# A change to a kernel

A Trainium2 kernel in Tile. Each change is traced through the code before it is run; then its result is given, and at the end why.

## The inputs

The reference program's inputs, by name, type and shape:

~~~text
x: float32 [3125, 256]
src: int32 [53125]
dst: int32 [53125]
edge_weight: float32 [53125]
L0_gnn_W0: float32 [128, 256]
L0_gnn_b0: float32 [128]
L0_gnn_W1: float32 [128, 128]
L0_gnn_b1: float32 [128]
L0_mix_wq: float32 [256, 256]
L0_mix_wk: float32 [256, 256]
L0_mix_wv: float32 [256, 256]
L0_mix_wo: float32 [256, 256]
L0_mix_bo: float32 [256]
L0_mix_ln_k_g: float32 [64]
L0_mix_ln_k_b: float32 [64]
L0_mix_ln_v_g: float32 [64]
L0_mix_ln_v_b: float32 [64]
L0_ffn_gate_w: float32 [256, 8]
L0_ffn_gate_b: float32 [8]
L0_ffn_w1: float32 [8, 256, 1024]
L0_ffn_b1: float32 [8, 1024]
L0_ffn_w2: float32 [8, 1024, 256]
L0_ffn_b2: float32 [8, 256]
~~~

## The kernel

This version passes the check below.

~~~python
from contextlib import ExitStack
import concourse.bass as bass
import concourse.tile as tile
from concourse import mybir
from concourse.masks import make_identity
from concourse._compat import with_exitstack
FP = mybir.dt.float32
BF = mybir.dt.bfloat16
I32 = mybir.dt.int32
AF = mybir.ActivationFunctionType
ALU = mybir.AluOpType
AX = mybir.AxisListType
PSUM = bass.MemoryType.PSUM
P = 128
N = 3125
D = 256
HD = 128
NE = 53125
NT = 25
NP = NT * P
LAST = N - (NT - 1) * P
SW = 512
STRIPS = [(s * SW, min(SW, NP - s * SW)) for s in range((NP + SW - 1) // SW)]
EL = 125
EK = NE // EL
EW = 5
NWIN = EK // EW
DUMP = NP * NP
NEXP = 8
CAP = 489
CT = [(j * P, min(P, CAP - j * P)) for j in range((CAP + P - 1) // P)]
F = 1024
FC = F // P
XROWS = NEXP * CAP + NP
EPS = 1e-5
FMAX = 3.4028234663852886e38
def rows_all(ap, offset, n):
    return bass.AP(tensor=ap.tensor, offset=ap.offset + offset, ap=[[0, P], [1, n]])
@with_exitstack
def gps_layer(ctx: ExitStack, tc: tile.TileContext, a: dict, out: bass.AP):
    nc = tc.nc
    adj = nc.dram_tensor("adj", [NP * NP + EW * P, 1], FP, kind="Internal").ap()
    keys = nc.dram_tensor("keys", [NE], FP, kind="Internal").ap()
    xbuf = nc.dram_tensor("xbuf", [XROWS, D], FP, kind="Internal").ap()
    ybuf = nc.dram_tensor("ybuf", [NEXP * CAP, D], FP, kind="Internal").ap()
    adj_rows = adj[0 : NP * NP].rearrange("(c r) one -> c (r one)", r=NP)
    const = ctx.enter_context(tc.tile_pool(name="const", bufs=1))
    keep = ctx.enter_context(tc.tile_pool(name="keep", bufs=1))
    small = ctx.enter_context(tc.tile_pool(name="small", bufs=3))
    ps_acc = ctx.enter_context(tc.tile_pool(name="ps_acc", bufs=4, space=PSUM))
    ps_mm = ctx.enter_context(tc.tile_pool(name="ps_mm", bufs=4, space=PSUM))
    def acc():
        return ps_acc.tile([P, SW], FP, tag="acc", name="acc")
    def mm():
        return ps_mm.tile([P, SW], FP, tag="mm", name="mm")
    ident = const.tile([P, P], FP)
    make_identity(nc, ident)
    eps_t = const.tile([P, 1], FP)
    nc.vector.memset(eps_t, EPS)
    xa = keep.tile([P, NT, D], FP, tag="xa", name="xa")
    xn = keep.tile([P, NT, D], FP, tag="xn", name="xn")
    def load_tiles(dst, src, t0, t1):
        full = min(t1, NT - 1)
        if full > t0:
            nc.sync.dma_start(
                dst[:, t0:full, :], src[t0 * P : full * P, :].rearrange("(t p) d -> p t d", p=P)
            )
        if t1 == NT:
            nc.sync.dma_start(dst[:LAST, NT - 1, :], src[(NT - 1) * P : N, :])
    def layer_norm(dst, src, nt):
        mv = small.tile([P, 4, 2], FP, tag="mv", name="mv")
        for j in range(nt):
            st = small.tile([P, 6], FP, tag="st", name="st")
            nc.vector.bn_stats(st, src[:, j, :])
            nc.vector.bn_aggr(mv[:, j, :], st)
        rs = small.tile([P, 4], FP, tag="rs", name="rs")
        nc.scalar.activation(rs[:, :nt], mv[:, :nt, 1], AF.Sqrt, bias=eps_t, scale=1.0)
        nc.vector.reciprocal(rs[:, :nt], rs[:, :nt])
        for j in range(nt):
            nc.vector.tensor_scalar(
                dst[:, j, :], src[:, j, :], mv[:, j, 0:1], rs[:, j : j + 1],
                op0=ALU.subtract, op1=ALU.mult,
            )
    def transposed(dst, src, nt):
        for d in range(2):
            pt = mm()
            for j in range(nt):
                nc.tensor.transpose(
                    pt[:, j * P : (j + 1) * P], src[:, j, d * P : (d + 1) * P], ident
                )
            nc.scalar.copy(dst[:, d, : nt * P], pt[:, : nt * P])
    def softmax(dst, src, nt, w):
        mx = small.tile([P, 4], FP, tag="mx", name="mx")
        nc.vector.tensor_reduce(mx[:, :nt], src, AX.X, ALU.max)
        nc.vector.tensor_tensor(
            dst, src, mx[:, :nt, None].to_broadcast([P, nt, w]), ALU.subtract
        )
        nc.scalar.activation(dst, dst, AF.Exp)
        sm = small.tile([P, 4], FP, tag="sm", name="sm")
        nc.vector.tensor_reduce(sm[:, :nt], dst, AX.X, ALU.add)
        nc.vector.reciprocal(sm[:, :nt], sm[:, :nt])
        nc.vector.tensor_tensor(
            dst, dst, sm[:, :nt, None].to_broadcast([P, nt, w]), ALU.mult
        )
    with ExitStack() as ph:
        build = ph.enter_context(tc.tile_pool(name="build", bufs=1))
        wide = ph.enter_context(tc.tile_pool(name="wide", bufs=4))
        junk = ph.enter_context(tc.tile_pool(name="junk", bufs=2))
        win = ph.enter_context(tc.tile_pool(name="win", bufs=4))
        att = ph.enter_context(tc.tile_pool(name="att", bufs=1))
        kvp = ph.enter_context(tc.tile_pool(name="kvp", bufs=2))
        zero = build.tile([P, NP], FP)
        nc.vector.memset(zero, 0.0)
        def key_of(dst, t_src, t_dst):
            ri = build.tile([EL, EK], I32, tag="ri", name="ri")
            ci = build.tile([EL, EK], I32, tag="ci", name="ci")
            nc.sync.dma_start(ri, t_src)
            nc.sync.dma_start(ci, t_dst)
            rf = build.tile([EL, EK], FP, tag="rf", name="rf")
            cf = build.tile([EL, EK], FP, tag="cf", name="cf")
            nc.vector.tensor_copy(rf, ri)
            nc.vector.tensor_copy(cf, ci)
            nc.vector.scalar_tensor_tensor(
                dst, cf, float(NP), rf, op0=ALU.mult, op1=ALU.add
            )
        key_f = build.tile([EL, EK], FP)
        key_of(key_f, a["src"], a["dst"])
        nc.sync.dma_start(keys.rearrange("(p k) -> p k", k=EK), key_f)
        key_c = build.tile([EL, EK], FP)
        key_of(key_c, a["src_c"], a["dst_c"])
        nc.vector.memset(xa[:, NT - 1, :], 0.0)
        load_tiles(xa, a["x"], 0, 4)
        load_tiles(xa, a["x"], 4, NT)
        di = build.tile([EL, EK], I32)
        nc.gpsimd.iota(
            di.rearrange("p (w j) -> p w j", j=EW), pattern=[[0, NWIN], [EL, EW]],
            base=DUMP, channel_multiplier=1,
        )
        to_dump = build.tile([EL, EK], FP)
        nc.vector.tensor_copy(to_dump, di)
        nc.vector.tensor_sub(to_dump, to_dump, key_c)
        ei = build.tile([EL, EW * EL], I32)
        nc.gpsimd.iota(ei, pattern=[[1, EW * EL]], base=0, channel_multiplier=-1)
        later = build.tile([EL, EW * EL], BF)
        nc.vector.tensor_scalar(later, ei, 0.0, None, op0=ALU.is_gt)
        sums = build.tile([EL, EK], FP)
        idx = build.tile([EL, EK], I32)
        for t in range(NT):
            nc.gpsimd.dma_start(adj_rows[t * P : (t + 1) * P, :], zero)
        nc.gpsimd.dma_start(
            adj[NP * NP :].rearrange("(p f) one -> p (f one)", p=P), zero[:, :EW]
        )
        def window(w):
            kb = wide.tile([P, EW * EL], FP, tag="kb", name="kb")
            vb = wide.tile([P, EW * EL], FP, tag="vb", name="vb")
            nc.sync.dma_start(kb, rows_all(keys, w * EW * EL, EW * EL))
            nc.sync.dma_start(vb, rows_all(a["edge_weight"], w * EW * EL, EW * EL))
            seen = win.tile([EL, EW], FP, tag="seen", name="seen")
            for j in range(EW):
                k = w * EW + j
                key = key_c[:, k : k + 1]
                n = (j + 1) * EL
                jk = junk.tile([EL, EW * EL], FP, tag="jk", name="jk")
                nc.vector.scalar_tensor_tensor(
                    jk[:, :n], kb[:EL, :n], key, vb[:EL, :n], op0=ALU.is_equal, op1=ALU.mult,
                    accum_out=sums[:, k : k + 1],
                )
                n = (EW - j) * EL
                jb = junk.tile([EL, EW * EL], BF, tag="jb", name="jb")
                nc.vector.scalar_tensor_tensor(
                    jb[:, :n], kb[:EL, j * EL :], key, later[:, :n], op0=ALU.is_equal,
                    op1=ALU.mult, accum_out=seen[:, j : j + 1],
                )
            cols = slice(w * EW, (w + 1) * EW)
            nc.vector.scalar_tensor_tensor(
                seen, seen, 0.0, to_dump[:, cols], op0=ALU.is_gt, op1=ALU.mult
            )
            nc.vector.tensor_add(idx[:, cols], seen, key_c[:, cols])
            for k in range(w * EW, (w + 1) * EW):
                sc = nc.gpsimd.indirect_dma_start(
                    out=adj,
                    out_offset=bass.IndirectOffsetOnAxis(ap=idx[:, k : k + 1], axis=0),
                    in_=sums[:, k : k + 1],
                    in_offset=None,
                    compute_op=ALU.add,
                )
                if k > w * EW:
                    tc.declare_no_dep(
                        sc.ins, group=f"window{w}", reason="cells of a window are distinct"
                    )
                tc.add_to_no_dep_group(f"window{w}", sc.ins)
        xnT = att.tile([P, 2, NP], FP)
        w_kv = att.tile([P, 2, 2 * D], FP)
        w_q = att.tile([P, 2, D], FP)
        w_o = att.tile([P, 2, D], FP)
        ln_g = att.tile([P, 8, 64], FP)
        ln_b = att.tile([P, 8, 64], FP)
        b_o = att.tile([P, D], FP)
        kvT = att.tile([P, 2, P], FP)
        kvo = att.tile([P, 2, D], FP)
        w_mix = att.tile([P, 2, D], FP)
        def att_weights():
            nc.sync.dma_start(w_kv, a["wkv"].rearrange("(c p) n -> p c n", p=P))
            nc.sync.dma_start(w_q, a["wq"].rearrange("(c p) n -> p c n", p=P))
            nc.sync.dma_start(w_o, a["woT"].rearrange("(c p) n -> p c n", p=P))
            nc.sync.dma_start(b_o, rows_all(a["bo"], 0, D))
            for i, (g, b) in enumerate((("ln_k_g", "ln_k_b"), ("ln_v_g", "ln_v_b"))):
                for dst, name in ((ln_g, g), (ln_b, b)):
                    v = a[name]
                    nc.sync.dma_start(
                        dst[:, 4 * i : 4 * i + 4, :],
                        bass.AP(tensor=v.tensor, offset=v.offset, ap=[[0, P], [0, 4], [1, 64]]),
                    )
            nc.vector.memset(kvT, 0.0)
        def norm_strip(s):
            c0, w = STRIPS[s]
            t0, nt = c0 // P, w // P
            layer_norm(xn[:, t0 : t0 + nt, :], xa[:, t0 : t0 + nt, :], nt)
            transposed(xnT[:, :, c0 : c0 + w], xn[:, t0 : t0 + nt, :], nt)
        pk = []
        def kv_tile(t):
            if not pk:
                pk.extend((acc(), acc()))
            pkv = mm()
            for d in range(2):
                nc.tensor.matmul(
                    pkv, xnT[:, d, t * P : (t + 1) * P], w_kv[:, d, :],
                    start=(d == 0), stop=(d == 1),
                )
            p3 = pkv.rearrange("p (h d) -> p h d", d=64)
            mean = small.tile([P, 8], FP, tag="kmean", name="kmean")
            nc.vector.tensor_reduce(mean, p3, AX.X, ALU.add)
            nc.vector.tensor_scalar_mul(mean, mean, 1.0 / 64.0)
            kv = kvp.tile([P, 8, 64], FP, tag="kv", name="kv")
            nc.vector.tensor_tensor(
                kv, p3, mean[:, :, None].to_broadcast([P, 8, 64]), ALU.subtract
            )
            sq = kvp.tile([P, 8, 64], FP, tag="sq", name="sq")
            nc.scalar.activation(sq, kv, AF.Square, scale=0.125)
            rs = small.tile([P, 8], FP, tag="krs", name="krs")
            nc.vector.tensor_reduce(rs, sq, AX.X, ALU.add)
            nc.scalar.activation(rs, rs, AF.Sqrt, bias=eps_t, scale=1.0)
            nc.vector.reciprocal(rs, rs)
            nc.vector.tensor_tensor(kv, kv, rs[:, :, None].to_broadcast([P, 8, 64]), ALU.mult)
            nc.vector.tensor_tensor(kv, kv, ln_g, ALU.mult)
            nc.vector.tensor_tensor(kv, kv, ln_b, ALU.add)
            n = P if t < NT - 1 else LAST
            for hp in range(2):
                nc.tensor.matmul(
                    pk[hp][:, :P], kv[:n, 4 + 2 * hp : 6 + 2 * hp, :], kv[:n, 2 * hp : 2 * hp + 2, :],
                    start=(t == 0), stop=(t == NT - 1),
                )
        def mix_weights():
            for hp in range(2):
                for s in range(2):
                    r = slice(64 * s, 64 * s + 64)
                    nc.vector.tensor_scalar_mul(kvT[r, hp, r], pk[hp][r, r], 1.0 / N)
            for hp in range(2):
                p = mm()
                nc.tensor.matmul(p[:, :D], kvT[:, hp, :], w_o[:, hp, :], start=True, stop=True)
                nc.vector.tensor_copy(kvo[:, hp, :], p[:, :D])
            for i in range(2):
                p = mm()
                for hp in range(2):
                    nc.tensor.matmul(
                        p[:, :D], w_q[:, hp, i * P : (i + 1) * P], kvo[:, hp, :],
                        start=(hp == 0), stop=(hp == 1),
                    )
                nc.vector.tensor_copy(w_mix[:, i, :], p[:, :D])
        def mix_tiles(t0, nt):
            p = mm()
            for j in range(nt):
                for d in range(2):
                    nc.tensor.matmul(
                        p[:, j * D : (j + 1) * D],
                        xnT[:, d, (t0 + j) * P : (t0 + j + 1) * P], w_mix[:, d, :],
                        start=(d == 0), stop=(d == 1),
                    )
            x = xa[:, t0 : t0 + nt, :]
            nc.vector.tensor_tensor(
                x, x, p[:, : nt * D].rearrange("p (t d) -> p t d", d=D), ALU.add
            )
            nc.vector.tensor_tensor(x, x, b_o[:, None, :].to_broadcast([P, nt, D]), ALU.add)
        steps = [lambda t=t: kv_tile(t) for t in range(NT)]
        steps.append(mix_weights)
        steps += [lambda t=t: mix_tiles(t, min(2, NT - t)) for t in range(0, NT, 2)]
        att_weights()
        slots = xbuf[: NEXP * CAP, :].rearrange("r d -> (r d)").rearrange("(p f) -> p f", p=P)
        n = NEXP * CAP * D // P // 3
        for i in range(3):
            nc.sync.dma_start(slots[:, i * n : (i + 1) * n], zero[:, :n])
        for s in range(len(STRIPS)):
            norm_strip(s)
        for w in range(NWIN):
            window(w)
            if w % 2 and w // 2 < len(steps):
                steps[w // 2]()
        for f in steps[NWIN // 2 :]:
            f()
    w0T = const.tile([P, 2, HD], FP)
    nc.sync.dma_start(w0T, a["w0T"].rearrange("(c p) n -> p c n", p=P))
    w1T = const.tile([P, HD], FP)
    nc.sync.dma_start(w1T, a["w1T"])
    b0 = const.tile([P, 1], FP)
    nc.sync.dma_start(b0, a["b0"].rearrange("(p one) -> p one", one=1))
    b1 = const.tile([P, HD], FP)
    nc.sync.dma_start(b1, rows_all(a["b1"], 0, HD))
    gate_w = const.tile([P, 2, NEXP], FP)
    nc.sync.dma_start(gate_w, a["gate_w"].rearrange("(c p) n -> p c n", p=P))
    gate_b = const.tile([P, NEXP], FP)
    nc.sync.dma_start(gate_b, rows_all(a["gate_b"], 0, NEXP))
    f_b1 = const.tile([P, NEXP, FC], FP)
    nc.sync.dma_start(f_b1, a["f_b1"].rearrange("p (e f) -> p e f", f=FC))
    ones = const.tile([P, P], FP)
    nc.vector.memset(ones, 1.0)
    ri = const.tile([P, P], I32)
    nc.gpsimd.iota(ri, pattern=[[1, P]], base=0, channel_multiplier=-1)
    upto = const.tile([P, P], FP)
    nc.vector.tensor_scalar(upto, ri, 0.0, None, op0=ALU.is_ge)
    pi = const.tile([P, NEXP], I32)
    nc.gpsimd.iota(pi, pattern=[[-1, NEXP]], base=NEXP, channel_multiplier=0)
    rev = const.tile([P, NEXP], FP)
    nc.vector.tensor_copy(rev, pi)
    ti = const.tile([P, NT], I32)
    nc.gpsimd.iota(ti, pattern=[[P, NT]], base=NEXP * CAP, channel_multiplier=1)
    no_slot = const.tile([P, NT], FP)
    nc.vector.tensor_copy(no_slot, ti)
    run = const.tile([P, NEXP], FP)
    nc.vector.memset(run, 0.0)
    wgt = const.tile([P, NT], FP)
    g_idx = const.tile([P, NT], I32)
    s_idx = const.tile([P, NT], I32)
    with ExitStack() as ph:
        gnn = ph.enter_context(tc.tile_pool(name="gnn", bufs=1))
        strip = ph.enter_context(tc.tile_pool(name="strip", bufs=2))
        apool = ph.enter_context(tc.tile_pool(name="apool", bufs=5))
        hT = gnn.tile([P, 2, NP], FP)
        g = gnn.tile([P, NT, HD], FP)
        CH = 5
        def spmm(s, stationary, n):
            c0, w = STRIPS[s]
            ps = [acc() for _ in range(n)]
            for q in range(NT // CH):
                at = apool.tile([P, CH, SW], FP, tag="at", name="at")
                nc.sync.dma_start(
                    at[:, :, :w],
                    adj_rows[q * CH * P : (q + 1) * CH * P, c0 : c0 + w].rearrange(
                        "(c p) r -> p c r", p=P
                    ),
                )
                for i in range(CH):
                    c = q * CH + i
                    for d in range(n):
                        nc.tensor.matmul(
                            ps[d][:, :w], stationary(c, d), at[:, i, :w],
                            start=(c == 0), stop=(c == NT - 1),
                        )
            return ps
        for s, (c0, w) in enumerate(STRIPS):
            t0, nt = c0 // P, w // P
            ps = spmm(s, lambda c, d: xn[:, c, d * P : (d + 1) * P], 2)
            nc.vector.tensor_copy(hT[:, 0, c0 : c0 + w], ps[0][:, :w])
            nc.scalar.copy(hT[:, 1, c0 : c0 + w], ps[1][:, :w])
            pg = mm()
            for j in range(nt):
                for d in range(2):
                    nc.tensor.matmul(
                        pg[:, j * HD : (j + 1) * HD],
                        hT[:, d, c0 + j * P : c0 + (j + 1) * P], w0T[:, d, :],
                        start=(d == 0), stop=(d == 1),
                    )
            nc.vector.tensor_copy(
                g[:, t0 : t0 + nt, :], pg[:, :w].rearrange("p (t d) -> p t d", d=HD)
            )
        s0 = keep.tile([P, NT, D], FP, tag="xn", name="s0")[:, :, :HD]
        for s, (c0, w) in enumerate(STRIPS):
            t0, nt = c0 // P, w // P
            (p,) = spmm(s, lambda c, d: g[:, c, :], 1)
            zT = strip.tile([P, SW], FP, tag="zT", name="zT")
            nc.scalar.activation(zT[:, :w], p[:, :w], AF.Identity, bias=b0, scale=1.0)
            pz = mm()
            for j in range(nt):
                nc.tensor.transpose(
                    pz[:, j * P : (j + 1) * P], zT[:, j * P : (j + 1) * P], ident
                )
            softmax(
                s0[:, t0 : t0 + nt, :], pz[:, :w].rearrange("p (t d) -> p t d", d=HD), nt, HD
            )
        for s, (c0, w) in enumerate(STRIPS):
            t0, nt = c0 // P, w // P
            (p,) = spmm(s, lambda c, d: s0[:, c, :], 1)
            zT = strip.tile([P, SW], FP, tag="zT", name="zT")
            nc.scalar.copy(zT[:, :w], p[:, :w])
            pz = mm()
            for j in range(nt):
                nc.tensor.matmul(
                    pz[:, j * HD : (j + 1) * HD], zT[:, j * P : (j + 1) * P], w1T,
                    start=True, stop=True,
                )
            s1 = strip.tile([P, 4, HD], FP, tag="s1", name="s1")[:, :nt, :]
            nc.vector.tensor_tensor(
                s1, pz[:, :w].rearrange("p (t d) -> p t d", d=HD),
                b1[:, None, :].to_broadcast([P, nt, HD]), ALU.add,
            )
            softmax(s1, s1, nt, HD)
            f = strip.tile([P, 4, D], FP, tag="f", name="f")[:, :nt, :]
            for j in range(0, nt, 2):
                m = min(2, nt - j)
                pt = mm()
                for i in range(m):
                    for d in range(2):
                        nc.tensor.transpose(
                            pt[:, i * D + d * P : i * D + (d + 1) * P],
                            hT[:, d, c0 + (j + i) * P : c0 + (j + i + 1) * P], ident,
                        )
                h3 = pt[:, : m * D].rearrange("p (t d) -> p t d", d=D)
                nc.vector.tensor_tensor(
                    f[:, j : j + m, :HD], h3[:, :, :HD], s0[:, t0 + j : t0 + j + m, :], ALU.add
                )
                nc.vector.tensor_tensor(
                    f[:, j : j + m, HD:], h3[:, :, HD:], s1[:, j : j + m, :], ALU.add
                )
            nc.scalar.activation(f, f, AF.Tanh)
            x = xa[:, t0 : t0 + nt, :]
            nc.vector.tensor_tensor(x, x, f, ALU.add)
            xm = strip.tile([P, 4, D], FP, tag="xm", name="xm")[:, :nt, :]
            layer_norm(xm, x, nt)
            xmT = strip.tile([P, 2, SW], FP, tag="xmT", name="xmT")
            transposed(xmT, xm, nt)
            pg = mm()
            for j in range(nt):
                for d in range(2):
                    nc.tensor.matmul(
                        pg[:, j * NEXP : (j + 1) * NEXP], xmT[:, d, j * P : (j + 1) * P],
                        gate_w[:, d, :], start=(d == 0), stop=(d == 1),
                    )
            def st(tag):
                return small.tile([P, 4, NEXP], FP, tag=tag, name=tag)[:, :nt, :]
            def st1(tag):
                return small.tile([P, 4], FP, tag=tag, name=tag)[:, :nt]
            def wide_(v):
                return v[:, :, None].to_broadcast([P, nt, NEXP])
            pr = st("pr")
            nc.vector.tensor_tensor(
                pr, pg[:, : nt * NEXP].rearrange("p (t e) -> p t e", e=NEXP),
                gate_b[:, None, :].to_broadcast([P, nt, NEXP]), ALU.add,
            )
            softmax(pr, pr, nt, NEXP)
            best = st1("best")
            nc.vector.tensor_reduce(best, pr, AX.X, ALU.max)
            oh = st("oh")
            nc.vector.tensor_tensor(oh, pr, wide_(best), ALU.is_ge)
            nc.vector.tensor_tensor(oh, oh, rev[:, None, :].to_broadcast([P, nt, NEXP]), ALU.mult)
            first = st1("first")
            nc.vector.tensor_reduce(first, oh, AX.X, ALU.max)
            nc.vector.tensor_tensor(oh, oh, wide_(first), ALU.is_equal)
            before = st("before")
            for j in range(nt):
                nc.vector.tensor_copy(before[:, j, :], run)
                nc.vector.tensor_add(run, run, oh[:, j, :])
            pp = mm()[:, : nt * NEXP]
            nc.tensor.matmul(pp, upto, oh, start=True, stop=False)
            nc.tensor.matmul(pp, ones, before, start=False, stop=True)
            pos = st1("pos")
            nc.vector.tensor_tensor(
                oh, oh, pp.rearrange("p (t e) -> p t e", e=NEXP), ALU.mult
            )
            nc.vector.tensor_reduce(pos, oh, AX.X, ALU.add)
            kept = st1("kept")
            nc.vector.tensor_scalar(kept, pos, float(CAP), None, op0=ALU.is_le)
            nc.vector.tensor_tensor(wgt[:, t0 : t0 + nt], best, kept, ALU.mult)
            row = st1("row")
            nc.vector.tensor_scalar(
                row, first, -float(CAP), float(NEXP * CAP - 1), op0=ALU.mult, op1=ALU.add
            )
            nc.vector.tensor_scalar(pos, pos, float(CAP), None, op0=ALU.min)
            nc.vector.tensor_tensor(row, row, pos, ALU.add)
            nc.vector.tensor_copy(g_idx[:, t0 : t0 + nt], row)
            ns = no_slot[:, t0 : t0 + nt]
            nc.vector.tensor_sub(row, row, ns)
            nc.vector.tensor_tensor(row, row, kept, ALU.mult)
            nc.vector.tensor_add(s_idx[:, t0 : t0 + nt], row, ns)
            for j in range(nt):
                t = t0 + j
                n = P if t < NT - 1 else LAST
                sc = nc.gpsimd.indirect_dma_start(
                    out=xbuf,
                    out_offset=bass.IndirectOffsetOnAxis(ap=s_idx[:n, t : t + 1], axis=0),
                    in_=xm[:n, j, :],
                    in_offset=None,
                )
                tc.declare_no_dep(sc.ins, group="slots", reason="tokens have rows of their own")
                tc.add_to_no_dep_group("slots", sc.ins)
    with ExitStack() as ph:
        wts = ph.enter_context(tc.tile_pool(name="wts", bufs=2))
        ffn = ph.enter_context(tc.tile_pool(name="ffn", bufs=2))
        fin = ph.enter_context(tc.tile_pool(name="fin", bufs=2))
        fc1 = ph.enter_context(tc.tile_pool(name="fc1", bufs=1))
        for e in range(NEXP):
            w1 = wts.tile([P, 2, F], FP, tag="w1", name="w1")
            nc.sync.dma_start(w1, a["f_w1"][e].rearrange("(c p) f -> p c f", p=P))
            w2 = wts.tile([P, FC, D], FP, tag="w2", name="w2")
            nc.sync.dma_start(w2, a["f_w2"][e].rearrange("(c p) d -> p c d", p=P))
            b2 = wts.tile([P, D], FP, tag="b2", name="b2")
            nc.sync.dma_start(b2, rows_all(a["f_b2"], e * D, D))
            r0, r1 = e * CAP, (e + 1) * CAP
            rw = r0 + CT[-1][0]
            xe = ffn.tile([P, 4, D], FP, tag="xe", name="xe")
            nc.sync.dma_start(xe[:, :3, :], xbuf[r0:rw, :].rearrange("(t p) d -> p t d", p=P))
            nc.sync.dma_start(xe[: CT[-1][1], 3, :], xbuf[rw:r1, :])
            xeT = ffn.tile([P, 2, CAP], FP, tag="xeT", name="xeT")
            for d in range(2):
                pt = mm()
                for j, (c0, n) in enumerate(CT):
                    nc.tensor.transpose(
                        pt[:, c0 : c0 + n], xe[:n, j, d * P : (d + 1) * P], ident[:n, :n]
                    )
                nc.scalar.copy(xeT[:, d, :], pt[:, :CAP])
            hm = ffn.tile([P, FC, CAP], FP, tag="hm", name="hm")
            for f in range(FC):
                p = acc()
                for d in range(2):
                    nc.tensor.matmul(
                        p[:, :CAP], w1[:, d, f * P : (f + 1) * P], xeT[:, d, :],
                        start=(d == 0), stop=(d == 1),
                    )
                nc.scalar.activation(
                    hm[:, f, :], p[:, :CAP], AF.Relu, bias=f_b1[:, e, f : f + 1], scale=1.0
                )
            ye = ffn.tile([P, 4, D], FP, tag="ye", name="ye")
            for j, (c0, n) in enumerate(CT):
                p = mm()
                for f in range(FC):
                    nc.tensor.matmul(
                        p[:n, :D], hm[:, f, c0 : c0 + n], w2[:, f, :],
                        start=(f == 0), stop=(f == FC - 1),
                    )
                nc.vector.tensor_tensor(ye[:n, j, :], p[:n, :D], b2[:n], ALU.add)
            nc.sync.dma_start(ybuf[r0:rw, :].rearrange("(t p) d -> p t d", p=P), ye[:, :3, :])
            nc.sync.dma_start(ybuf[rw:r1, :], ye[: CT[-1][1], 3, :])
        lim = fc1.tile([P, 3], FP)
        nc.vector.memset(lim[:, 0:1], 1e4)
        nc.vector.memset(lim[:, 1:2], -1e4)
        nc.vector.memset(lim[:, 2:3], 0.0)
        for c0, w in STRIPS:
            t0, nt = c0 // P, w // P
            y = fin.tile([P, 4, D], FP, tag="y", name="y")
            for j in range(nt):
                t = t0 + j
                n = P if t < NT - 1 else LAST
                nc.gpsimd.indirect_dma_start(
                    out=y[:n, j, :],
                    out_offset=None,
                    in_=ybuf,
                    in_offset=bass.IndirectOffsetOnAxis(ap=g_idx[:n, t : t + 1], axis=0),
                )
                nc.scalar.activation(y[:n, j, :], y[:n, j, :], AF.Copy, scale=wgt[:n, t : t + 1])
            yv = y[:n, :nt, :]
            for i in range(3):
                mk = fin.tile([P, 4, D], I32, tag="mk", name="mk")[:n, :nt, :]
                if i == 0:
                    nc.vector.tensor_scalar(mk, yv, FMAX, None, op0=ALU.is_gt)
                elif i == 1:
                    nc.vector.tensor_scalar(mk, yv, -FMAX, None, op0=ALU.is_lt)
                else:
                    nc.vector.tensor_tensor(mk, yv, yv, ALU.not_equal)
                nc.vector.copy_predicated(
                    yv, mk, lim[:n, i : i + 1, None].to_broadcast([n, nt, D])
                )
            nc.vector.tensor_tensor(yv, yv, xa[:n, t0 : t0 + nt, :], ALU.add)
            if t0 + nt < NT:
                nc.sync.dma_start(
                    out[c0 : c0 + w, :].rearrange("(t p) d -> p t d", p=P), y[:, :nt, :]
                )
            else:
                nc.sync.dma_start(out[c0:N, :], y[:LAST, 0, :])
def kernel(**inputs):
    import numpy as np
    import concourse.bacc as bacc
    from concourse.bass_utils import run_bass_kernel_spmd
    v = {k: np.asarray(x) for k, x in inputs.items()}
    by_column = lambda x: x.reshape(EK, EL).T
    laid = {
        "x": v["x"],
        "src": v["src"].reshape(EL, EK),
        "dst": v["dst"].reshape(EL, EK),
        "src_c": by_column(v["src"]),
        "dst_c": by_column(v["dst"]),
        "edge_weight": v["edge_weight"],
        "w0T": v["L0_gnn_W0"].T,
        "b0": v["L0_gnn_b0"],
        "w1T": v["L0_gnn_W1"].T,
        "b1": v["L0_gnn_b1"],
        "wq": v["L0_mix_wq"],
        "wkv": np.concatenate([v["L0_mix_wk"].T, v["L0_mix_wv"].T], axis=1),
        "woT": v["L0_mix_wo"].T,
        "bo": v["L0_mix_bo"],
        "ln_k_g": v["L0_mix_ln_k_g"],
        "ln_k_b": v["L0_mix_ln_k_b"],
        "ln_v_g": v["L0_mix_ln_v_g"],
        "ln_v_b": v["L0_mix_ln_v_b"],
        "gate_w": v["L0_ffn_gate_w"],
        "gate_b": v["L0_ffn_gate_b"],
        "f_w1": v["L0_ffn_w1"],
        "f_b1": v["L0_ffn_b1"].reshape(NEXP, FC, P).transpose(2, 0, 1).reshape(P, NEXP * FC),
        "f_w2": v["L0_ffn_w2"],
        "f_b2": v["L0_ffn_b2"].reshape(NEXP * D),
    }
    nc = bacc.Bacc("TRN2", target_bir_lowering=False, num_devices=1)
    arrays, args = {}, {}
    for name, x in laid.items():
        x = np.ascontiguousarray(x)
        arrays[f"in_{name}"] = x
        args[name] = nc.dram_tensor(
            f"in_{name}", x.shape, mybir.dt.from_np(x.dtype), kind="ExternalInput"
        ).ap()
    out = nc.dram_tensor("out_0", (N, D), FP, kind="ExternalOutput").ap()
    with tile.TileContext(nc) as tc:
        gps_layer(tc, args, out)
    r = run_bass_kernel_spmd(nc, [arrays], core_ids=[0])
    return r.results[0]["out_0"]
~~~

## The check

Each version is built for the chip and then run in the instruction-level simulator with its race detector on. The run must end, and the outputs must be finite and agree with the reference within bounds. A version can fail by a data race, a semaphore race, a deadlock, NaN or inf, wrong values, a read of memory that it has not written, or a refusal by the build. The simulator fills memory that was never written with NaN and refuses most reads of bytes that still belong to an earlier tile. Tile gives a tile its slot at its first write; tiles of one tag take their slots in the order in which the code first writes them, while other ready work may be reordered; a deadlock over slots is found when the kernel is built.

## Change 1, to the kernel above

~~~diff
--- before.py
+++ after.py
@@ -32,6 +32,7 @@
 F = 1024
 FC = F // P
 XROWS = NEXP * CAP + NP
+XW = 2 * D + 8
 EPS = 1e-5
 FMAX = 3.4028234663852886e38
 def rows_all(ap, offset, n):
@@ -41,8 +42,7 @@
     nc = tc.nc
     adj = nc.dram_tensor("adj", [NP * NP + EW * P, 1], FP, kind="Internal").ap()
     keys = nc.dram_tensor("keys", [NE], FP, kind="Internal").ap()
-    xbuf = nc.dram_tensor("xbuf", [XROWS, D], FP, kind="Internal").ap()
-    ybuf = nc.dram_tensor("ybuf", [NEXP * CAP, D], FP, kind="Internal").ap()
+    xbuf = nc.dram_tensor("xbuf", [XROWS, XW], FP, kind="Internal").ap()
     adj_rows = adj[0 : NP * NP].rearrange("(c r) one -> c (r one)", r=NP)
     const = ctx.enter_context(tc.tile_pool(name="const", bufs=1))
     keep = ctx.enter_context(tc.tile_pool(name="keep", bufs=1))
@@ -285,10 +285,15 @@
         steps.append(mix_weights)
         steps += [lambda t=t: mix_tiles(t, min(2, NT - t)) for t in range(0, NT, 2)]
         att_weights()
-        slots = xbuf[: NEXP * CAP, :].rearrange("r d -> (r d)").rearrange("(p f) -> p f", p=P)
-        n = NEXP * CAP * D // P // 3
-        for i in range(3):
-            nc.sync.dma_start(slots[:, i * n : (i + 1) * n], zero[:, :n])
+        empty = att.tile([P, XW], FP)
+        nc.vector.memset(empty, 0.0)
+        nc.vector.memset(empty[:, 2 * D + 1 : 2 * D + 2].bitcast(I32), NP)
+        n = NEXP * CAP // P
+        nc.sync.dma_start(
+            xbuf[: n * P, :].rearrange("(p t) d -> p t d", p=P),
+            empty[:, None, :].to_broadcast([P, n, XW]),
+        )
+        nc.sync.dma_start(xbuf[n * P : NEXP * CAP, :], empty[: NEXP * CAP - n * P, :])
         for s in range(len(STRIPS)):
             norm_strip(s)
         for w in range(NWIN):
@@ -327,8 +332,8 @@
     nc.vector.tensor_copy(no_slot, ti)
     run = const.tile([P, NEXP], FP)
     nc.vector.memset(run, 0.0)
-    wgt = const.tile([P, NT], FP)
-    g_idx = const.tile([P, NT], I32)
+    tok = const.tile([P, NT], I32)
+    nc.gpsimd.iota(tok, pattern=[[P, NT]], base=0, channel_multiplier=1)
     s_idx = const.tile([P, NT], I32)
     with ExitStack() as ph:
         gnn = ph.enter_context(tc.tile_pool(name="gnn", bufs=1))
@@ -421,9 +426,16 @@
                     f[:, j : j + m, HD:], h3[:, :, HD:], s1[:, j : j + m, :], ALU.add
                 )
             nc.scalar.activation(f, f, AF.Tanh)
-            x = xa[:, t0 : t0 + nt, :]
-            nc.vector.tensor_tensor(x, x, f, ALU.add)
-            xm = strip.tile([P, 4, D], FP, tag="xm", name="xm")[:, :nt, :]
+            rows = strip.tile([P, 4, XW], FP, tag="rows", name="rows")[:, :nt, :]
+            x = rows[:, :, D : 2 * D]
+            nc.vector.tensor_tensor(x, xa[:, t0 : t0 + nt, :], f, ALU.add)
+            if t0 + nt < NT:
+                nc.sync.dma_start(
+                    out[c0 : c0 + w, :].rearrange("(t p) d -> p t d", p=P), x
+                )
+            else:
+                nc.sync.dma_start(out[c0:N, :], x[:LAST, 0, :])
+            xm = rows[:, :, :D]
             layer_norm(xm, x, nt)
             xmT = strip.tile([P, 2, SW], FP, tag="xmT", name="xmT")
             transposed(xmT, xm, nt)
@@ -468,14 +480,15 @@
             nc.vector.tensor_reduce(pos, oh, AX.X, ALU.add)
             kept = st1("kept")
             nc.vector.tensor_scalar(kept, pos, float(CAP), None, op0=ALU.is_le)
-            nc.vector.tensor_tensor(wgt[:, t0 : t0 + nt], best, kept, ALU.mult)
+            nc.vector.tensor_copy(rows[:, :, 2 * D], best)
+            nc.vector.tensor_copy(
+                rows[:, :, 2 * D + 1].bitcast(I32), tok[:, t0 : t0 + nt]
+            )
             row = st1("row")
             nc.vector.tensor_scalar(
                 row, first, -float(CAP), float(NEXP * CAP - 1), op0=ALU.mult, op1=ALU.add
             )
-            nc.vector.tensor_scalar(pos, pos, float(CAP), None, op0=ALU.min)
             nc.vector.tensor_tensor(row, row, pos, ALU.add)
-            nc.vector.tensor_copy(g_idx[:, t0 : t0 + nt], row)
             ns = no_slot[:, t0 : t0 + nt]
             nc.vector.tensor_sub(row, row, ns)
             nc.vector.tensor_tensor(row, row, kept, ALU.mult)
@@ -486,7 +499,7 @@
                 sc = nc.gpsimd.indirect_dma_start(
                     out=xbuf,
                     out_offset=bass.IndirectOffsetOnAxis(ap=s_idx[:n, t : t + 1], axis=0),
-                    in_=xm[:n, j, :],
+                    in_=rows[:n, j, :],
                     in_offset=None,
                 )
                 tc.declare_no_dep(sc.ins, group="slots", reason="tokens have rows of their own")
@@ -494,8 +507,12 @@
     with ExitStack() as ph:
         wts = ph.enter_context(tc.tile_pool(name="wts", bufs=2))
         ffn = ph.enter_context(tc.tile_pool(name="ffn", bufs=2))
-        fin = ph.enter_context(tc.tile_pool(name="fin", bufs=2))
+        fin = ph.enter_context(tc.tile_pool(name="fin", bufs=3))
         fc1 = ph.enter_context(tc.tile_pool(name="fc1", bufs=1))
+        lim = fc1.tile([P, 3], FP)
+        nc.vector.memset(lim[:, 0:1], 1e4)
+        nc.vector.memset(lim[:, 1:2], -1e4)
+        nc.vector.memset(lim[:, 2:3], 0.0)
         for e in range(NEXP):
             w1 = wts.tile([P, 2, F], FP, tag="w1", name="w1")
             nc.sync.dma_start(w1, a["f_w1"][e].rearrange("(c p) f -> p c f", p=P))
@@ -505,7 +522,7 @@
             nc.sync.dma_start(b2, rows_all(a["f_b2"], e * D, D))
             r0, r1 = e * CAP, (e + 1) * CAP
             rw = r0 + CT[-1][0]
-            xe = ffn.tile([P, 4, D], FP, tag="xe", name="xe")
+            xe = ffn.tile([P, 4, XW], FP, tag="xe", name="xe")
             nc.sync.dma_start(xe[:, :3, :], xbuf[r0:rw, :].rearrange("(t p) d -> p t d", p=P))
             nc.sync.dma_start(xe[: CT[-1][1], 3, :], xbuf[rw:r1, :])
             xeT = ffn.tile([P, 2, CAP], FP, tag="xeT", name="xeT")
@@ -527,7 +544,6 @@
                 nc.scalar.activation(
                     hm[:, f, :], p[:, :CAP], AF.Relu, bias=f_b1[:, e, f : f + 1], scale=1.0
                 )
-            ye = ffn.tile([P, 4, D], FP, tag="ye", name="ye")
             for j, (c0, n) in enumerate(CT):
                 p = mm()
                 for f in range(FC):
@@ -535,45 +551,31 @@
                         p[:n, :D], hm[:, f, c0 : c0 + n], w2[:, f, :],
                         start=(f == 0), stop=(f == FC - 1),
                     )
-                nc.vector.tensor_tensor(ye[:n, j, :], p[:n, :D], b2[:n], ALU.add)
-            nc.sync.dma_start(ybuf[r0:rw, :].rearrange("(t p) d -> p t d", p=P), ye[:, :3, :])
-            nc.sync.dma_start(ybuf[rw:r1, :], ye[: CT[-1][1], 3, :])
-        lim = fc1.tile([P, 3], FP)
-        nc.vector.memset(lim[:, 0:1], 1e4)
-        nc.vector.memset(lim[:, 1:2], -1e4)
-        nc.vector.memset(lim[:, 2:3], 0.0)
-        for c0, w in STRIPS:
-            t0, nt = c0 // P, w // P
-            y = fin.tile([P, 4, D], FP, tag="y", name="y")
-            for j in range(nt):
-                t = t0 + j
-                n = P if t < NT - 1 else LAST
-                nc.gpsimd.indirect_dma_start(
-                    out=y[:n, j, :],
-                    out_offset=None,
-                    in_=ybuf,
-                    in_offset=bass.IndirectOffsetOnAxis(ap=g_idx[:n, t : t + 1], axis=0),
-                )
-                nc.scalar.activation(y[:n, j, :], y[:n, j, :], AF.Copy, scale=wgt[:n, t : t + 1])
-            yv = y[:n, :nt, :]
-            for i in range(3):
-                mk = fin.tile([P, 4, D], I32, tag="mk", name="mk")[:n, :nt, :]
-                if i == 0:
-                    nc.vector.tensor_scalar(mk, yv, FMAX, None, op0=ALU.is_gt)
-                elif i == 1:
-                    nc.vector.tensor_scalar(mk, yv, -FMAX, None, op0=ALU.is_lt)
-                else:
-                    nc.vector.tensor_tensor(mk, yv, yv, ALU.not_equal)
-                nc.vector.copy_predicated(
-                    yv, mk, lim[:n, i : i + 1, None].to_broadcast([n, nt, D])
-                )
-            nc.vector.tensor_tensor(yv, yv, xa[:n, t0 : t0 + nt, :], ALU.add)
-            if t0 + nt < NT:
-                nc.sync.dma_start(
-                    out[c0 : c0 + w, :].rearrange("(t p) d -> p t d", p=P), y[:, :nt, :]
-                )
-            else:
-                nc.sync.dma_start(out[c0:N, :], y[:LAST, 0, :])
+                y = fin.tile([P, D], FP, tag="y", name="y")[:n]
+                nc.vector.tensor_tensor(y, p[:n, :D], b2[:n], ALU.add)
+                nc.scalar.activation(y, y, AF.Copy, scale=xe[:n, j, 2 * D : 2 * D + 1])
+                for i in range(3):
+                    mk = fin.tile([P, D], I32, tag="mk", name="mk")[:n]
+                    if i == 0:
+                        nc.vector.tensor_scalar(mk, y, FMAX, None, op0=ALU.is_gt)
+                    elif i == 1:
+                        nc.vector.tensor_scalar(mk, y, -FMAX, None, op0=ALU.is_lt)
+                    else:
+                        nc.vector.tensor_tensor(mk, y, y, ALU.not_equal)
+                    nc.vector.copy_predicated(y, mk, lim[:n, i : i + 1].to_broadcast([n, D]))
+                nc.vector.tensor_tensor(y, y, xe[:n, j, D : 2 * D], ALU.add)
+                sc = nc.gpsimd.indirect_dma_start(
+                    out=out,
+                    out_offset=bass.IndirectOffsetOnAxis(
+                        ap=xe[:n, j, 2 * D + 1 : 2 * D + 2].bitcast(I32), axis=0
+                    ),
+                    in_=y,
+                    in_offset=None,
+                    bounds_check=N - 1,
+                    oob_is_err=False,
+                )
+                tc.declare_no_dep(sc.ins, group="out", reason="tokens have rows of their own")
+                tc.add_to_no_dep_group("out", sc.ins)
 def kernel(**inputs):
     import numpy as np
     import concourse.bacc as bacc
~~~

### Trace

1. The hunks in order.
- `XW = 2 * D + 8` = 520 columns, 2080 bytes per row.
- `xbuf` becomes `[XROWS, 520]`; `ybuf` goes.
- The zero fill of the slots becomes a fill from the new tile `empty` `[128, 520]` in pool `att`, with `NP` as I32 in column 513.
- `wgt` and `g_idx` go; `tok` `[128, 25]` I32 comes from an iota.
- New tag `rows` `[128, 4, 520]` in `strip` replaces tag `xm`; `x` is columns 256:512, `xm` is columns 0:256; `x` is stored to `out`.
- `best` goes to column 512 and `tok` to column 513; the clamp of `pos` goes.
- The scatter source becomes `rows[:n, j, :]`.
- `fin` gets 3 buffers; `lim` moves ahead of the expert loop.
- `xe` widens to 520 columns.
- `ye` goes; each expert chunk is scaled, cleaned, added to its residual and scattered into `out` with `bounds_check=N - 1`.

2. The fill of `xbuf`. `NEXP * CAP` = 3912 and `n` = 3912 // 128 = 30. The first DMA covers rows 0 to 3839 as `[128, 30, 520]` from a step-0 source. The Trainium skill, page "DMA: Bandwidth & Descriptors", allows a source to repeat and forbids it only for a destination; each destination row is named once here. The second DMA covers rows 3840 to 3911 from `empty[:72, :]`. Is `empty` fully written? `nc.vector.memset(empty, 0.0)` covers all 520 columns and the second memset overwrites column 513 with 3200. All 3912 slot rows therefore start defined.

3. Space in the first phase, per partition. `keep` 2 × 25600 = 51200. `build`: `zero` 12800, ten `[125, 425]` tiles at 1700 = 17000, `ei` 2500, `later` 1250, total 33550. `wide` 4 × 5000 = 20000. `junk` 7500. `att`: 25600 + 4096 + 2048 + 2048 + 4096 + 1024 + 1024 + 2048 + 2048 = 44032, plus `empty` 2080. `kvp` 8192. The sum is about 167 KB plus small tiles, well under 208 KiB.

4. Space in the second phase. `keep` 51200, `gnn` 25600 + 12800 = 38400, `apool` 5 × 10240 = 51200. `strip` per buffer: `zT` 2048, `s1` 2048, `f` 4096, `rows` 8320, `xmT` 4096 = 20608, twice = 41216. The sum is 182016 plus a few KB of `const` and `small`, against about 212992. It fits with room. Third phase: `wts` 2 × 17408, `ffn` 2 × (8320 + 3912 + 15648) = 55760, `fin` 3 × 2048; with `keep` about 148 KB.

5. `tok`. The iota gives `tok[p, t] = 128 t + p`: 0 at the first element, 3124 at `[52, 24]`, the last real token since `LAST` = 53. The copy into column 513 is I32 to I32 with values far below 2^24, so they survive exactly.

6. Who writes each column of `rows` before the scatter reads it? Strip 0 has `nt` = 4.
- Columns 256:512: `nc.vector.tensor_tensor(x, xa[:, t0 : t0 + nt, :], f, ALU.add)`.
- Columns 0:256: `layer_norm(xm, x, nt)`; source and destination are disjoint.
- Column 512: `nc.vector.tensor_copy(rows[:, :, 2 * D], best)`.
- Column 513: the copy of `tok`.
- Columns 514 to 519: every other use of the name `rows` in the diff is a read, and no memset touches it.

The read is `in_=rows[:n, j, :]`, all 520 columns. For strip 0, `j` = 0, `n` = 128, bytes 2056 to 2079 of each partition of the tile are read without any write under this tile's name. Does the slot hold fresh bytes? `strip` opens after the first `ExitStack` closed, so its space can be that of released tiles of `build`, `wide` or `att`. The same six columns stay unwritten at strip 2, which reuses a slot of tag `rows` (2 buffers), and at strip 6 with `n` = 53. Either the bytes were never written or they belong to an earlier tile; both are reads the simulator does not accept as defined. The finding: the first slot scatter reads six columns that this tile never wrote.

7. If that read were let through as NaN, where would it go? The six columns land in `xbuf` columns 514:520 and return in `xe`. The transposes read `xe[:n, j, d * P : (d + 1) * P]`, columns 0:256; the scale reads column 512, the residual 256:512, the index 513. No compute instruction and no store to `out` takes columns 514:520. Only on that route would the run go on; the read itself comes first.

8. Removal of the clamp on `pos`. `row` = −489 · `first` + 3911 + `pos`. For expert 0, `first` = 8 gives `row` = `pos` − 1; for expert 7, `first` = 1 gives 3422 + `pos`, at most 3911 for a kept token. For a dropped token `(row - ns) * kept` is 0 and `s_idx` is `ns`, a row of its own in 3912 to 7111, below `XROWS` = 7112. The clamp served only `g_idx`, which is gone.

9. Values of `out`. The strip store writes the residual for every token: rows 0 to 3071 in six strips, then `x[:LAST, 0, :]` into rows 3072 to 3124. A dropped token keeps that value, matching the old weight of 0. A kept token is overwritten with `y * best + x`, where `kept` was 1. `xa` is no longer updated in the second phase and is not read in the third phase. Empty slots carry index 3200, above 3124, and the call passes `oob_is_err=False`; the Trainium skill does not say how such rows are handled, and the arguments indicate they are skipped.

10. Order of the writes to `out`. The scatters join group `"out"` and drop dependencies only among themselves; each token holds one slot, so their valid rows are distinct. The strip stores are not in that group, so their write-after-write edge to the scatters is not waived by any line. The first `declare_no_dep` call meets an empty group, which waives nothing.

11. Third-phase operands. `xe[:n, 3, :]` is loaded for 105 partitions and `CT[-1]` = (384, 105) limits every read of chunk 3 to those. `y` and `mk` are written in full over `[:n]` before use; `mk` takes three tiles per chunk from 3 slots, each released after its `copy_predicated`. The add reading `p[:n, :D]` has one PSUM input. All SBUF inputs start at partition 0. `lim` is written before the loop. PSUM tags `acc` and `mm` keep their counts.

12. Weighing. Space, indices, values and ordering hold in steps 2 to 5 and 8 to 11. The fault of step 6 is certain on every schedule and is met at the first scatter of strip 0, ahead of anything in the third phase. The remaining doubt is whether a DMA read of those six columns is refused or only carries NaN harmlessly into `xbuf`; since the slot very likely lies over released tiles, refusal is expected. The forecast is a failure by a read of `rows[:, :, 514:520]`, memory this tile has not written.

Verdict before the run: it reads memory that it has not written, or goes out of bounds (chance of passing: 17 in 100).

### Result

The version read memory that it had not written, or went out of bounds.

~~~text
RuntimeError: Attempt to read data for sbuf tensor rows_5531 (id: 1403) accessed memory that's potentially conflicting with
  - jk_4520 (line 163, id: 1278)
~~~

## Trying a fix

Step 6 found this fault. The refused tile, `rows_5531`, is of tag `rows`, whose columns 514 to 519 nothing writes before `in_=rows[:n, j, :]` reads all 520. Those bytes still belong to `jk_4520`, a `junk` tile of the closed first phase.

~~~diff
--- before.py
+++ after.py
@@ -428,4 +428,5 @@
             nc.scalar.activation(f, f, AF.Tanh)
             rows = strip.tile([P, 4, XW], FP, tag="rows", name="rows")[:, :nt, :]
+            nc.vector.memset(rows[:, :, 2 * D + 2 :], 0.0)
             x = rows[:, :, D : 2 * D]
             nc.vector.tensor_tensor(x, xa[:, t0 : t0 + nt, :], f, ALU.add)
~~~

The memset covers the six padding columns for every `nt`, so each scatter reads 520 written columns. It takes no space and touches no column that carries data. What remains is the unexercised third phase: the skipping of index 3200 in empty slots, the index bits read from `xe`, and the order of the scatters into `out` after the strip stores. The recount finds no fault there, so a pass is likely. Chance of passing: 86 in 100.

The patched version passed the check.

The run confirms that the memset closes the refused read and that the third phase, reached now, passes with index 3200 in the empty slots; the patched version was not run on a chip. The patch defines the bytes that the check refused and keeps the whole change. By the code the output does not depend on those bytes, so the patch quiets the check and leaves the result of the kernel as it would be without it. It adds one Vector memset per strip and still moves six columns that no compute uses. `empty` and `xe` are filled over all 520 columns, so the code shows no second place to mend.

## Why change 1 failed

The rule comes from the check: the simulator refuses most reads of bytes that still belong to an earlier tile. A tile opened over released space owns only what is written under its own name.

In the original kernel the scatter read `xm[:n, j, :]`, whose 256 columns `layer_norm` wrote in full.

By the code only the checker objects: the stale bytes would be copied into `xbuf` and `xe`, where compute and the scatter into `out` use columns 0:514 alone (not run on a chip).

The trace in hindsight. Step 6 decided it, by listing the writers of each column of `rows` against the width that the scatter reads.

Its candidates for the earlier owner, "`build`, `wide` or `att`", were a guess; the message names a tile of pool `junk`. The doubt of steps 7 and 12, refusal or harmless NaN, is settled as refusal. Step 12's "first scatter of strip 0" stays likely; the message does not name it. Step 9 on `oob_is_err=False` and step 10 on the empty group rested on unprinted builder behaviour; the patched version bears them out in the simulator only. The trace named no second fault, and none showed.

To carry over. When a change packs several fields into one padded row tile and a DMA moves the whole row, list the writer of each column range against the row width. Padding columns that nothing writes are still read by that DMA.
